# A change to a kernel

A Trainium2 kernel in raw Bass. Each change is traced through the code before it is run; then its result is given, and at the end why.

## The inputs

From the reference program:

~~~python
kernel_name = 'mk_adj_resnorm_d2_adj_r2_60d248'
~~~

The reference program's inputs, by name, type and shape:

~~~text
x: float32 [32, 256, 128]
adj: float32 [32, 256, 256]
L0_gnn_w_se: float32 [3, 128]
L0_gnn_b_se: float32 [3]
L0_gnn_conv1_w: float32 [128, 128, 1]
L0_gnn_bn1_g: float32 [128]
L0_gnn_bn1_b: float32 [128]
L0_gnn_bn1_m: float32 [128]
L0_gnn_bn1_v: float32 [128]
L0_gnn_conv2_w: float32 [128, 128, 17]
L0_gnn_bn2_g: float32 [128]
L0_gnn_bn2_b: float32 [128]
L0_gnn_bn2_m: float32 [128]
L0_gnn_bn2_v: float32 [128]
L0_gnn_w_msg: float32 [128, 128]
L0_gnn_b_msg: float32 [128]
L0_gnn_w_ih: float32 [384, 256]
L0_gnn_b_ih: float32 [384]
L0_gnn_w_hh: float32 [384, 128]
L0_gnn_b_hh: float32 [384]
L1_gnn_eps: float32 [1]
L1_gnn_W1: float32 [128, 256]
L1_gnn_b1: float32 [256]
L1_gnn_W2: float32 [256, 128]
L1_gnn_b2: float32 [128]
~~~

## The kernel

This version passes the check below. Parts that the changes do not touch are left out, as marked.

~~~python
import concourse.bass as bass
from concourse import mybir
from contextlib import ExitStack
import numpy as np
B, N, D = 32, 256, 128
TAPS = 17
HID = 256
NSE = 3
EPS = 1e-5
GB = 4
GROUPS = B // GB
P = 128
PAR = N // P
T = N // PAR
PAIRS = GB // 2
COLS = GB * N
PC = COLS // PAIRS
BLK = PC // P
PAD = (TAPS // 2) // PAR
TL = T + 2 * PAD
NM, NP_, NR = (TAPS + 1) // 2, (TAPS + 1) // 2, TAPS // 2
SLOT = {("conv1", 0): 0}
for _name, _n in (("M", NM), ("A", NP_), ("B", NR), ("hid", 3), ("nmp", 3), ("conv", 3)):
    for _k in range(_n):
        SLOT[(_name, _k)] = len(SLOT)
NSLOT = len(SLOT)
S_M, S_A, S_B, S_GATE = (SLOT[(n, 0)] for n in ("M", "A", "B", "hid"))
# ... lines 28 to 30 left out
SROWS = 96
SQ_MASK, LIN_ONE, A_MUL, A_ADD, B_MUL, B_ADD = range(6)
# ... lines 33 to 46 left out
def laid_out(a):
# ... lines 48 to 58 left out
    bn = [f[f"L0_gnn_bn{k}_{v}"] for k in (1, 2) for v in "gbmv"]
    vec = np.stack(bn + list(f["L0_gnn_b_ih"].reshape(3, P)) + list(f["L0_gnn_b_hh"].reshape(3, P))
# ... lines 61 to 72 left out
def gnn_kernel(nc, t, out):
# ... lines 74 to 76 left out
    ACT = mybir.ActivationFunctionType
    x_v = t["x"].rearrange("g d b r t -> g d (b r t)")
    adj_v = t["adj"].rearrange("g m b r q n -> g m (b r q n)")
    out_v = out.rearrange("(g h b) (t r) d -> g h t b (r d)", h=PAIRS, b=GB // PAIRS, r=PAR)
    ctx = ExitStack()
    with ctx:
        def sb(name, shape, dt=fp32):
            return ctx.enter_context(nc.sbuf_tensor(name, shape, dt))
        def sem(name):
            return ctx.enter_context(nc.semaphore(name))
        cst = sb("cst", [P, P + 6])
        ident = cst[:, 0:P]
        first_w = sb("first_w", [P, NVEC + P + SROWS])
        vec = first_w[:, 0:NVEC]
        c1raw = first_w[:, NVEC:NVEC + P]
        seraw = first_w[:, NVEC + P:NVEC + P + SROWS]
        later_w = sb("later_w", [P, P + HID + 2 * D + 2 * P])
        wmsgT = later_w[:, 0:P]
        w1raw = later_w[:, P:P + HID]
        w2 = later_w[:, P + HID:P + HID + 2 * D].rearrange("p (f d) -> p f d", d=D)
# ... lines 97 to 106 stand in the diff
        minus_half = sb("minus_half", [P, BLK])
        epst = sb("epst", [P, 2, BLK])
        diag = sb("diag", [P, P])
        wh = sb("wh", [P, NSLOT, P], f32r)
        wl = sb("wl", [P, NSLOT, P], f32r)
        w1h = sb("w1h", [P, HID], f32r)
        w1l = sb("w1l", [P, HID], f32r)
        wseh = sb("wseh", [P, SROWS], f32r)
        wsel = sb("wsel", [P, SROWS], f32r)
        xv = [sb(f"xv{i}", [P, COLS]) for i in range(2)]
        xh = [sb(f"xh{i}", [P, COLS], f32r) for i in range(2)]
        xl = [sb(f"xl{i}", [P, COLS], f32r) for i in range(2)]
        sv = sb("sv", [SROWS, PAIRS, PC])
        sA = sb("sA", [SROWS, PAIRS, PC], f32r)
        sB = sb("sB", [SROWS, PAIRS, PC], f32r)
        msgh = sb("msgh", [P, PAIRS, BLK, D], f32r)
        msgl = sb("msgl", [P, PAIRS, BLK, D], f32r)
        adjT = sb("adjT", [P, GB, PAR, N])
        amat = sb("amat", [P, GB, PAR, N])
        mh = sb("mh", [P, GB, PAR, N], f32r)
# ... lines 127 to 133 left out
        usum = sb("usum", [P, GB, PAR, T])
        pre = usum
        xch = sb("xch", [P, GB, PAR, T], f32r)
        xcl = sb("xcl", [P, GB, PAR, T], f32r)
        gbuf = sb("gbuf", [P, 3, PAIRS, PC])
        tr, tz, ghn = (gbuf[:, i, :, :] for i in range(3))
        gwork = sb("gwork", [P, 2, PAIRS, PC])
        nn, xw = gwork[:, 0, :, :], gwork[:, 1, :, :]
        stats = sb("stats", [P, 2, PAIRS, BLK, 6])
        mv = sb("mv", [P, 2, PAIRS, BLK, 2])
        rstd = sb("rstd", [P, 2, PAIRS, BLK])
        xn = sb("xn", [P, PAIRS, BLK, D])
        msg = xn
        hh = sb("hh", [P, PAIRS, PC], f32r)
        hl = sb("hl", [P, PAIRS, PC], f32r)
        tail = sb("tail", [P, (HID // P + 1) * COLS])
        hid = tail[:, 0:HID // P * COLS].rearrange("p (h f n) -> p h f n", h=PAIRS, f=HID // P)
        ot = tail[:, HID // P * COLS:].rearrange("p (h k d) -> p h k d", h=PAIRS, k=BLK)
        c2raw = tail[:, 0:TAPS * P].rearrange("p (k o) -> p k o", k=TAPS)
        msum = gwork[:, :, :, :].rearrange("p a h n -> p (a h n)")[:, 0:NM * P].rearrange("p (k o) -> p k o", k=NM)
        graw = gbuf[:, :, :, :].rearrange("p a h n -> p (a h n)")[:, 0:9 * P].rearrange("p (k o) -> p k o", k=9)
        fb = [ctx.enter_context(nc.psum_tensor(f"front{i}", [P, PC], fp32)) for i in range(2)]
        bb = [ctx.enter_context(nc.psum_tensor(f"back{i}", [P, PC], fp32)) for i in range(3)]
        cb = [ctx.enter_context(nc.psum_tensor(f"conv{i}", [P, PC], fp32)) for i in range(3)]
        count = {}
        def stage(name, per_group):
            count[name] = (sem(name), per_group)
            return name
        X_LOADED = stage("x_loaded", 16)
        ADJ_LOADED = stage("adj_loaded", 16)
        STORED = [stage(f"out{h}_stored", 16) for h in range(PAIRS)]
        XH_READY = stage("xh_ready", 2)
        XL_READY = stage("xl_ready", 2)
        C1_FULL = stage("conv1_full", 2)
        H1_READY = stage("h1_ready", 2)
        DV_READY = stage("h1_diff_ready", 2)
        STH_READY = stage("stream_high_ready", 3)
# ... lines 171 to 176 stand in the diff
        S_FULL = stage("se_full", 2)
        SV_READY = stage("sv_ready", 2)
        SW_READY = stage("sw_ready", 2)
        SHI_READY = stage("s_high_ready", 2)
        SLO_READY = stage("s_low_ready", 2)
        MSG_FULL = stage("msg_full", 2)
        MSUM_READY = stage("msg_sum_ready", 2)
        MSGH_READY = stage("msg_high_ready", 2)
        MSG_READY = stage("msg_ready", 2)
        DIST_FULL = stage("dist_full", 4)
        E_READY = stage("exp_ready", 4)
        A_READY = stage("a_ready", 4)
        AH_READY = stage("a_high_ready", 4)
        AL_READY = stage("a_low_ready", 4)
        ADJE_READY = stage("adjT_eps_ready", 4)
        ADJH_READY = stage("adj_high_ready", 4)
        ADJL_READY = stage("adj_low_ready", 4)
        NMP_FULL = stage("nmp_full", 2)
        NH_READY = stage("nmp_high_ready", 2)
        NL_READY = stage("nmp_low_ready", 2)
# ... lines 197 to 215 left out
        XN_READY = stage("xn_ready", 2)
        XNH_READY = stage("xn_high_ready", 2)
        XNL_READY = stage("xn_low_ready", 2)
        XNB_READY = stage("xnb_ready", 2)
        AGG_FULL = stage("agg_full", 2)
        HH_READY = stage("h_high_ready", 2)
        HL_READY = stage("h_low_ready", 2)
        W1_FULL = stage("w1_full", 4)
        HID_READY = stage("hid_ready", 4)
        W2_FULL = stage("w2_full", 2)
        V_READY = stage("v_ready", 2)
        OT_READY = stage("out_ready", 2)
        consts_loaded = sem("consts_loaded")
        first_loaded = sem("first_loaded")
        conv2_loaded = sem("conv2_loaded")
        gates_loaded = sem("gates_loaded")
        later_loaded = sem("later_loaded")
        exponent_set = sem("exponent_set")
        pads_zeroed = sem("pads_zeroed")
        bn_var_ready = sem("bn_var_ready")
# ... lines 236 to 243 stand in the diff
            s, per = count[name]
            v = g * per + j
            if not (isinstance(v, int) and v <= 0):
                eng.wait_ge(s, v)
        def done(ins, name):
            s, per = count[name]
            ins.then_inc(s, 16 if per == 16 else 1)
        def blocks(ap):
            return ap.rearrange("p (k c) -> p k c", c=P)
        def flat(ap):
            return ap.rearrange("p b r n -> p (b r n)")
        def full(ap):
            return ap.bitcast(fp32)
        def cols(h):
            return slice(h * PC, (h + 1) * PC)
        def gate_bank(h, k):
            return bb[(4 * h + k) % 3][:, :]
        def back_bank(n):
            return bb[n % 3][:, :]
        Y_TILE, AGG_TILE, HID_TILE, OUT_TILE = 8, 10, 12, 16
# ... lines 264 to 274 left out
        def _(sp):
# ... lines 276 to 279 left out
            def store(g):
                for h in range(PAIRS):
# ... lines 282 to 284 left out
            def prologue():
                sp.dma_start(first_w[:, :], t["first"]).then_inc(first_loaded, 16)
                load_x(0, 0)
                sp.dma_start(c2raw, t["conv2"]).then_inc(conv2_loaded, 16)
                sp.dma_start(later_w[:, :], t["later"]).then_inc(later_loaded, 16)
                load_adj(0)
                sp.dma_start(graw, t["gates"]).then_inc(gates_loaded, 16)
# ... lines 292 to 304 left out
            def last(g, u):
                store(g)
                for h in range(PAIRS):
# ... lines 308 to 310 left out
        def _(pool):
            def differences(g):
                wait(pool, H1_READY, g, 2)
                wait(pool, ST_READY[1], g - 1, 1)
                done(pool.tensor_tensor(dv[:, 0, :, :], h1[:, :, 0, :], h1[:, :, 1, :], ALU.subtract), DV_READY)
                wait(pool, ST_READY[2], g - 1, 1)
                done(pool.tensor_tensor(dv[:, 1, :, 0:TL - 1], h1[:, :, 0, 1:TL], h1[:, :, 1, 0:TL - 1],
                                        ALU.subtract), DV_READY)
            def rsqrt(k, g, h):
                wait(pool, MV[k], g, h + 1)
                done(pool.tensor_tensor(rstd[:, k, h, :], mv[:, k, h, :, 1], epst[:, k, :], ALU.add), VE[k])
                wait(pool, VE[k], g, h + 1)
                done(pool.tensor_tensor(rstd[:, k, h, :], rstd[:, k, h, :], minus_half[:, :], ALU.pow), RSTD[k])
            def residual(g, u):
                for h in range(PAIRS):
                    wait(pool, XW_READY, g, h + 1)
                    done(pool.tensor_tensor(xw[:, h, :], xw[:, h, :], xv[u][:, cols(h)], ALU.mult), XWX_READY)
            def add_b2(g, h):
                wait(pool, XN_READY, g, h + 1)
                wait(pool, STORED[h], g - 1, 16)
                done(pool.tensor_tensor(ot[:, h, :, :], xn[:, h, :, :],
                                        b2bc.unsqueeze(1).to_broadcast([P, BLK, D]), ALU.add), XNB_READY)
            def mask(g, b):
                wait(pool, E_READY, g, b + 1)
                wait(pool, ADJ_LOADED, g, 16)
                done(pool.tensor_tensor(amat[:, b, :, :], amat[:, b, :, :], adjT[:, b, :, :], ALU.mult),
                     A_READY)
            def add_diagonal(g, b):
                a = adjT[:, b, :, :].rearrange("p r n -> p (r n)")
                dg = bass.AP(a.tensor, a.offset, [a.ap[0], [N + P, PAR], [1, P]])
                wait(pool, A_READY, g, b + 1)
                done(pool.tensor_tensor(dg, dg, diag[:, :].unsqueeze(1).to_broadcast([P, PAR, P]), ALU.add), ADJE_READY)
            def adj_low(g, b):
                wait(pool, ADJH_READY, g, b + 1)
                done(pool.tensor_tensor(ml[:, b, :, :], adjT[:, b, :, :], full(mh[:, b, :, :]), ALU.subtract),
# ... lines 346 to 352 stand in the diff
                pool.memset(epst[:, 0, :], 4 * EPS).then_inc(pads_zeroed, 1)
                pool.memset(epst[:, 1, :], EPS).then_inc(pads_zeroed, 1)
                pool.wait_ge(exponent_set, 1)
                pool.wait_ge(bn_var_ready, 1)
                pool.tensor_tensor(rs[:, :], rs[:, :], minus_half[:, 0:2], ALU.pow).then_inc(bn_rsqrt_ready, 1)
                pool.wait_ge(pads_zeroed, 4)
# ... lines 359 to 365 stand in the diff
                for b in range(GB):
                    adj_low(0, b)
            def steady(s, u, front):
                gb, gm = s - 1, s
                residual(gb, 1 - u)
                rsqrt(0, gb, 0)
                rsqrt(0, gb, 1)
                add_b2(gb, 0)
                add_b2(gb, 1)
                for b in range(GB):
                    mask(gm, b)
                rsqrt(1, gb, 0)
                rsqrt(1, gb, 1)
                for b in range(GB):
                    add_diagonal(gm, b)
                if front:
                    differences(s + 1)
                for b in range(GB):
                    adj_low(gm, b)
# ... lines 385 to 394 left out
        def _(act):
            def high(dst, src, name):
                done(act.activation(dst, src, ACT.Copy), name)
            def x_high(g, u):
                wait(act, X_LOADED, g, 16)
                for h in range(PAIRS):
                    high(xh[u][:, cols(h)], xv[u][:, cols(h)], XH_READY)
            def h1_out(g, h):
# ... lines 403 to 406 left out
                done(act.activation(h1[:, 2 * h:2 * h + 2, :, PAD:PAD + T].rearrange("p b r t -> p (b r) t"),
                                    blocks(cb[h][:, :]), ACT.Relu, bias=bn[:, 2:3], scale=bn[:, 0:1]), H1_READY)
            def se_values(g, h):
                wait(act, S_FULL, g, h + 1)
                done(act.activation(sv[:, h, :], fb[h][0:SROWS, :], ACT.Identity,
                                    bias=sescale[:, 0:1], scale=cst[0:SROWS, P + SQ_MASK:P + SQ_MASK + 1]), SV_READY)
            def se_high(g, h):
                wait(act, SW_READY, g, h + 1)
                act.activation(sA[:, h, :], sv[:, h, :], ACT.Identity,
                               bias=cst[0:SROWS, P + A_ADD:P + A_ADD + 1], scale=cst[0:SROWS, P + A_MUL:P + A_MUL + 1])
                done(act.activation(sB[:, h, :], sv[:, h, :], ACT.Identity,
                                    bias=cst[0:SROWS, P + B_ADD:P + B_ADD + 1],
                                    scale=cst[0:SROWS, P + B_MUL:P + B_MUL + 1]), SHI_READY)
# ... lines 420 to 422 left out
            def msg_high(g, h):
                wait(act, MSUM_READY, g, h + 1)
                done(act.activation(msgh[:, h, :, :], msg[:, h, :, :], ACT.Relu), MSGH_READY)
            def a_high(g, b):
                wait(act, A_READY, g, b + 1)
                high(mh[:, b, :, :], amat[:, b, :, :], AH_READY)
            def adj_high(g, b):
                wait(act, NMP_FULL, g, b // 2 + 1)
                wait(act, ADJE_READY, g, b + 1)
                high(mh[:, b, :, :], adjT[:, b, :, :], ADJH_READY)
            def xn_high(g, h):
                wait(act, XN_READY, g, h + 1)
                high(hh[:, h, :], xn[:, h, :, :].rearrange("p k d -> p (k d)"), XNH_READY)
            def nmp_high(g, h):
                wait(act, NMP_FULL, g, h + 1)
                high(nmph[:, cols(h)], fb[h][:, :], NH_READY)
            def gates(g, h):
                wait(act, HN_FULL, g, h + 1)
                done(act.activation(ghn[:, h, :], gate_bank(h, 1), ACT.Identity, bias=gbias[:, 2:3], scale=0.5), GHN_READY)
                wait(act, R_FULL, g, h + 1)
                done(act.activation(tr[:, h, :], gate_bank(h, 0), ACT.Tanh, bias=gbias[:, 0:1], scale=0.5), TR_READY)
                wait(act, Z_FULL, g, h + 1)
# ... lines 445 to 457 stand in the diff
            def hidden(g, h):
                for f in range(2):
                    wait(act, W1_FULL, g, 2 * h + f + 1)
                    done(act.activation(hid[:, h, f, :], back_bank(HID_TILE + 2 * h + f), ACT.Relu,
                                        bias=vec[:, B1 + f:B1 + f + 1]), HID_READY)
            def prologue():
                act.dma_start(cst[:, :], t["consts"]).then_inc(consts_loaded, 16)
                act.wait_ge(first_loaded, 16)
                act.activation(wh[:, 0, :], c1raw, ACT.Copy)
                act.activation(wseh[:, :], seraw, ACT.Copy).then_inc(w_high, 1)
                x_high(0, 0)
# ... lines 469 to 488 stand in the diff
                for b in range(GB):
                    a_high(0, b)
                act.wait_ge(gates_loaded, 16)
                act.activation(wh[:, S_GATE:S_GATE + 9, :], graw, ACT.Copy).then_inc(w_high, 1)
                act.activation(w1h[:, :], w1raw, ACT.Copy).then_inc(w_high, 1)
                nmp_high(0, 0)
                nmp_high(0, 1)
                xconv_high(0, 0)
                h1_out(1, 0)
                h1_out(1, 1)
                for b in range(GB):
                    adj_high(0, b)
                xconv_high(0, 1)
            def steady(s, u, front):
                gb, gm, gf = s - 1, s, s + 1
                se_values(gm, 0)
                se_values(gm, 1)
                se_high(gm, 0)
                se_high(gm, 1)
                msg_high(gm, 0)
                msg_high(gm, 1)
                gates(gb, 0)
                gates(gb, 1)
                if front:
                    x_high(gf, 1 - u)
                xn_high(gb, 0)
                xn_high(gb, 1)
                exps(gm, 0)
                exps(gm, 1)
                h_high(gb, 0)
                h_high(gb, 1)
                exps(gm, 2)
# ... lines 521 to 527 left out
                xconv_high(gm, 0)
                if front:
                    h1_out(gf, 0)
                nmp_high(gm, 0)
                if front:
                    h1_out(gf, 1)
                nmp_high(gm, 1)
# ... lines 535 to 537 left out
                xconv_high(gm, 1)
# ... lines 539 to 552 left out
        def _(dve):
            def low(dst, src, hi, name):
                done(dve.tensor_tensor(dst, src, full(hi), ALU.subtract), name)
            def x_low(g, u, h):
                wait(dve, XH_READY, g, h + 1)
                low(xl[u][:, cols(h)], xv[u][:, cols(h)], xh[u][:, cols(h)], XL_READY)
            def split(g, st):
                src = (h1[:, :, 1, :], dv[:, 0, :, :], dv[:, 1, :, :])[st]
                if st == 0:
                    wait(dve, H1_READY, g, 2)
                else:
                    wait(dve, DV_READY, g, st)
                wait(dve, CONV_FULL[st], g - 1, 1)
                done(dve.tensor_copy(sth[:, st, :, :], src), STH_READY)
                wait(dve, STH_READY, g, st + 1)
                low(stl[:, st, :, :], src, sth[:, st, :, :], ST_READY[st])
            def se_rows(g, h):
                wait(dve, SV_READY, g, h + 1)
                done(dve.scalar_tensor_tensor(sv[:, h, :], fb[h][0:SROWS, :], vec[0:SROWS, BSE:BSE + 1], sv[:, h, :],
                                              ALU.add, ALU.mult), SW_READY)
            def se_low(g, h):
                wait(dve, SHI_READY, g, h + 1)
                dve.scalar_tensor_tensor(sA[0:32, h, :], sv[0:32, h, :], cst[0:32, P + A_MUL:P + A_MUL + 1],
                                         full(sA[0:32, h, :]), ALU.mult, ALU.subtract)
                done(dve.scalar_tensor_tensor(sB[64:96, h, :], sv[64:96, h, :], cst[64:96, P + B_MUL:P + B_MUL + 1],
                                              full(sB[64:96, h, :]), ALU.mult, ALU.subtract), SLO_READY)
            def messages(g, h):
                wait(dve, MSG_FULL, g, h + 1)
                wait(dve, NMP_FULL, g - 1, h + 1)
                done(dve.tensor_tensor(msg[:, h, :, :], blocks(fb[h][:, :]),
                                       bmsg.unsqueeze(1).to_broadcast([P, BLK, D]), ALU.add), MSUM_READY)
            def msg_low(g, h):
                wait(dve, MSGH_READY, g, h + 1)
                done(dve.scalar_tensor_tensor(msgl[:, h, :, :], msg[:, h, :, :], 0.0, full(msgh[:, h, :, :]),
                                              ALU.max, ALU.subtract), MSG_READY)
            def a_low(g, b):
                wait(dve, AH_READY, g, b + 1)
                low(ml[:, b, :, :], amat[:, b, :, :], mh[:, b, :, :], AL_READY)
            def nmp_low(g, h):
                wait(dve, NH_READY, g, h + 1)
                low(nmpl[:, cols(h)], fb[h][:, :], nmph[:, cols(h)], NL_READY)
            def shared_sum(g, u, par):
# ... lines 595 to 610 stand in the diff
                done(dve.scalar_tensor_tensor(ghn[:, h, :], tr[:, h, :], 1.0, ghn[:, h, :], ALU.add, ALU.mult), T1_READY)
                wait(dve, IN_FULL, g, h + 1)
                wait(dve, T1_READY, g, h + 1)
                done(dve.tensor_tensor(ghn[:, h, :], gate_bank(h, 3), ghn[:, h, :], ALU.add), T2_READY)
            def gates_end(g, h):
                wait(dve, N_READY, g, h + 1)
                done(dve.tensor_tensor(tr[:, h, :], tz[:, h, :], nn[:, h, :], ALU.mult), F_READY)
                wait(dve, XWX_READY, g, h + 1)
                wait(dve, F_READY, g, h + 1)
                done(dve.tensor_tensor(tr[:, h, :], tr[:, h, :], xw[:, h, :], ALU.add), Y2_READY)
            def norm_stats(k, g, h, src):
                for q in range(BLK):
                    last = dve.bn_stats(stats[:, k, h, q, :], src(q))
                done(last, STATS[k])
                wait(dve, STATS[k], g, h + 1)
                dve.nop(nofuse=True)
                for q in range(BLK):
                    last = dve.bn_aggr(mv[:, k, h, q, :], stats[:, k, h, q, :])
                done(last, MV[k])
            def norm_apply(k, g, h, src, dst, ready):
                wait(dve, RSTD[k], g, h + 1)
                for q in range(BLK):
                    last = dve.tensor_scalar(dst(q), src(q), mv[:, k, h, q, 0:1], rstd[:, k, h, q:q + 1],
                                             ALU.subtract, ALU.mult)
# ... lines 635 to 643 left out
            def xn_low(g, h):
                wait(dve, XNH_READY, g, h + 1)
                low(hl[:, h, :], xn[:, h, :, :].rearrange("p k d -> p (k d)"), hh[:, h, :], XNL_READY)
            def h_low(g, h):
                wait(dve, HH_READY, g, h + 1)
                low(hl[:, h, :], back_bank(AGG_TILE + h), hh[:, h, :], HL_READY)
            def out_stats(g, h):
# ... lines 651 to 653 left out
                done(dve.tensor_tensor(row, back_bank(OUT_TILE + h), row, ALU.add), V_READY)
# ... lines 655 to 657 left out
                norm_apply(1, g, h, lambda q: ot[:, h, q, :], lambda q: ot[:, h, q, :], OT_READY)
            def prologue():
                n = [0]
                def link(ins):
                    n[0] += 1
                    ins.then_inc(prep_chain, 1)
                    dve.wait_ge(prep_chain, n[0])
                def w_low_part(dst, src, hi, k):
                    dve.wait_ge(w_high, k)
                    dve.tensor_tensor(dst, src, full(hi), ALU.subtract).then_inc(w_low, 1)
                dve.wait_ge(first_loaded, 16)
                dve.tensor_scalar(rs[:, 0:1], vec[:, BN1_V:BN1_V + 1], EPS, None, ALU.add)
                dve.tensor_scalar(rs[:, 1:2], vec[:, BN2_V:BN2_V + 1], EPS, None, ALU.add).then_inc(bn_var_ready, 1)
                dve.wait_ge(w_high, 1)
                dve.tensor_tensor(wsel[:, :], seraw, full(wseh[:, :]), ALU.subtract)
                w_low_part(wl[:, 0, :], c1raw, wh[:, 0, :], 1)
                dve.wait_ge(bn_rsqrt_ready, 1)
                for k in range(2):
                    c = 3 * k
                    link(dve.tensor_tensor(bn[:, c:c + 1], rs[:, k:k + 1], vec[:, 4 * k:4 * k + 1], ALU.mult))
# ... lines 678 to 687 stand in the diff
                link(dve.tensor_tensor(gbias[:, 0:3], vec[:, BIH:BIH + 3], vec[:, BHH:BHH + 3], ALU.add))
                link(dve.tensor_scalar(gbias[:, 0:2], gbias[:, 0:2], 0.5, None, ALU.mult))
# ... lines 690 to 721 stand in the diff
                x_low(1, 1, 1)
# ... lines 723 to 730 stand in the diff
                xconv_low(0, 0)
                split(1, 0)
                pre_sum(0, 1)
                split(1, 1)
                xconv_low(0, 1)
                split(1, 2)
            def steady(s, u, front):
                gb, gm, gf = s - 1, s, s + 1
                se_rows(gm, 0)
                se_rows(gm, 1)
                messages(gm, 0)
                messages(gm, 1)
                se_low(gm, 0)
                se_low(gm, 1)
                msg_low(gm, 0)
                msg_low(gm, 1)
                gates(gb, 1 - u, 0)
                gates_end(gb, 0)
                gates(gb, 1 - u, 1)
                y_stats(gb, 0)
                gates_end(gb, 1)
                y_apply(gb, 0)
                y_stats(gb, 1)
# ... lines 754 to 765 left out
                pre_sum(gm, 0)
# ... lines 767 to 775 left out
                if front:
                    split(gf, 0)
                pre_sum(gm, 1)
                if front:
                    split(gf, 1)
                xconv_low(gm, 1)
                if front:
                    split(gf, 2)
# ... lines 784 to 794 left out
                h_low(g, 0)
                h_low(g, 1)
                out_stats(g, 0)
                out_stats(g, 1)
                out_apply(g, 0)
                out_apply(g, 1)
            run(dve, prologue, steady, last)
        @block.tensor
        def _(pe):
            def products(bank, terms, first=True, last=True):
                todo = [(a, b) for (ah, al, bh, bl) in terms for (a, b) in ((ah, bh), (ah, bl), (al, bh))]
                for k, (a, b) in enumerate(todo):
                    ins = pe.matmul(bank, a, b, start=first and k == 0, stop=last and k == len(todo) - 1)
                return ins
            def weights(name, k):
                i = SLOT[(name, k)]
                return wh[:, i, :], wl[:, i, :]
            def taps(g, st, k0, k1):
                n = (NM, NP_, NR)[st]
# ... lines 814 to 820 stand in the diff
                for k in range(k0, k1):
                    ins = products(bank, [weights("MAB"[st], k) + (sth[:, st, :, k:k + T], stl[:, st, :, k:k + T])],
                                   first=k == 0, last=k == n - 1)
# ... lines 824 to 830 stand in the diff
                wait(pe, NL_READY, g - 1, h + 1)
                wait(pe, XL_READY, g, h + 1)
                done(products(fb[h][0:SROWS, :], [(wseh[:, :], wsel[:, :], xh[u][:, cols(h)], xl[u][:, cols(h)])]), S_FULL)
            def messages(g, u, h):
                wait(pe, SW_READY, g, h + 1)
                for q in range(BLK):
                    ins = pe.matmul(fb[h][:, q * P:(q + 1) * P], xv[u][:, h * PC + q * P:h * PC + (q + 1) * P], wmsgT,
                                    start=True, stop=True)
                done(ins, MSG_FULL)
            def distances(g, b):
                if b < 2:
                    wait(pe, MSUM_READY, g, b + 1)
                else:
                    wait(pe, E_READY, g, b - 1)
                wait(pe, SLO_READY, g, b // 2 + 1)
                h, o = b // 2, (b % 2) * N
                for rm in range(PAR):
                    ins = pe.matmul(fb[b % 2][:, rm * N:(rm + 1) * N], sA[:, h, o + rm * P:o + (rm + 1) * P],
                                    sB[:, h, o:o + N], start=True, stop=True)
                done(ins, DIST_FULL)
            def gather(bank, lhs, rhs):
                for b in range(2):
                    ins = products(bank[:, b * N:(b + 1) * N], [lhs(b, rm) + rhs(b, rm) for rm in range(PAR)])
                return ins
# ... lines 855 to 860 left out
            def gates(g, u, h):
                xx = (xh[u][:, cols(h)], xl[u][:, cols(h)])
                nm = (nmph[:, cols(h)], nmpl[:, cols(h)])
                xc = (xch[:, 2 * h:2 * h + 2, :, :].rearrange("p b r t -> p (b r t)"),
                      xcl[:, 2 * h:2 * h + 2, :, :].rearrange("p b r t -> p (b r t)"))
# ... lines 866 to 876 left out
                if h == 0:
                    wait(pe, XCL_READY, g, 2)
# ... lines 879 to 884 left out
            def y_transpose(g, h):
                wait(pe, (GHN_READY, TZ_READY)[h], g, 2)
                wait(pe, Y2_READY, g, h + 1)
                for q in range(BLK):
                    ins = pe.transpose(back_bank(Y_TILE + h)[:, q * P:(q + 1) * P], tr[:, h, q * P:(q + 1) * P], ident)
                done(ins, Y_FULL)
            def aggregate(g, h):
                if h == 0:
                    wait(pe, T2_READY, g, 2)
                wait(pe, XNL_READY, g, h + 1)
                wait(pe, ADJL_READY, g, 2 * h + 2)
                block = lambda b, rm: slice((2 * b + rm) * P, (2 * b + rm + 1) * P)
                done(gather(back_bank(AGG_TILE + h), lambda b, rm: (hh[:, h, block(b, rm)], hl[:, h, block(b, rm)]),
                            lambda b, rm: (mh[:, 2 * h + b, rm, :], ml[:, 2 * h + b, rm, :])), AGG_FULL)
            def mlp1(g, h):
                for f in range(2):
                    wait(pe, ((XN_READY, HL_READY), (HL_READY, HID_READY))[h][f], g, 2 - f)
                    wait(pe, HL_READY, g, h + 1)
                    done(products(back_bank(HID_TILE + 2 * h + f),
                                  [(w1h[:, f * P:(f + 1) * P], w1l[:, f * P:(f + 1) * P], hh[:, h, :], hl[:, h, :])]), W1_FULL)
            def mlp2(g, h):
                wait(pe, HID_READY, g, 2 * h + 2)
                for q in range(BLK):
                    for f in range(2):
                        ins = pe.matmul(back_bank(OUT_TILE + h)[:, q * P:(q + 1) * P], hid[:, h, f, q * P:(q + 1) * P],
                                        w2[:, f, :], start=f == 0, stop=f == 1)
# ... lines 911 to 931 stand in the diff
                taps(0, A, 4, 6)
# ... lines 933 to 949 stand in the diff
                embed(gm, u, 1)
                taps(gm, M, 0, 7)
                messages(gm, u, 0)
                messages(gm, u, 1)
                gates(gb, ub, 0)
                gates(gb, ub, 1)
                y_transpose(gb, 0)
                taps(gm, M, 7, NM)
                taps(gm, A, 0, 3)
                y_transpose(gb, 1)
                taps(gm, A, 3, 8)
                distances(gm, 0)
                distances(gm, 1)
                aggregate(gb, 0)
                taps(gm, A, 8, NP_)
                taps(gm, B_, 0, 1)
                aggregate(gb, 1)
                distances(gm, 2)
                distances(gm, 3)
                mlp1(gb, 0)
                taps(gm, B_, 1, 2)
                mlp1(gb, 1)
                mlp2(gb, 0)
                taps(gm, B_, 2, 3)
                mlp2(gb, 1)
                if front:
                    conv1(gf, ub, 0)
                nmp(gm, 0)
                if front:
                    conv1(gf, ub, 1)
                taps(gm, B_, 3, 4)
                nmp(gm, 1)
                taps(gm, B_, 4, NR)
# ... lines 983 to 1012 left out
~~~

## The check

Each version is built for the chip and then run in the instruction-level simulator with its race detector on. The run must end, and the outputs must be finite and agree with the reference within bounds. A version can fail by a data race, a semaphore race, a deadlock, NaN or inf, wrong values, a read of memory that it has not written, or a refusal by the build. The simulator fills memory that was never written with NaN and refuses most reads of bytes that still belong to an earlier tile.

## Change 1, to the kernel above

~~~diff
--- before.py
+++ after.py
@@ -97,10 +97,8 @@
         bmsg = later_w[:, P + HID + 2 * D:2 * P + HID + 2 * D]
         b2bc = later_w[:, 2 * P + HID + 2 * D:3 * P + HID + 2 * D]
         rs = sb("rs", [P, 2])
-        ones = sb("ones", [P, P])
+        one = sb("one", [P, 1])
         three = sb("three", [P, 1])
-        bn2_diag = sb("bn2_diag", [P, P])
-        bn2_row = sb("bn2_row", [P, P])
         bn = sb("bn", [P, 6])
         gbias = sb("gbias", [P, 4])
         sescale = sb("sescale", [SROWS, 1])
@@ -171,6 +169,7 @@
         ST_READY = [stage(f"stream{n}_ready", 1) for n in "MAB"]
         CONV_FULL = [stage(f"conv{n}_full", 1) for n in "MAB"]
         U_READY = stage("usum_ready", 2)
+        XSUM_READY = stage("xconv_sum_ready", 2)
         PRE_READY = stage("pre_ready", 2)
         XCH_READY = stage("xconv_high_ready", 2)
         XCL_READY = stage("xconv_low_ready", 2)
@@ -236,8 +235,7 @@
         bn_rsqrt_ready = sem("bn_rsqrt_ready")
         bn_ready = sem("bn_ready")
         prep_chain = sem("prep_chain")
-        bn2_row_full = sem("bn2_row_full")
-        w_scaled = sem("w_scaled")
+        tap_sums = sem("tap_sums")
         w_high = sem("w_high")
         w_low = sem("w_low")
         def wait(eng, name, g, j):
@@ -346,7 +344,7 @@
                      ADJL_READY)
             def prologue():
                 pool.memset(minus_half[:, :], -0.5).then_inc(exponent_set, 1)
-                pool.memset(ones[:, :], 1.0).then_inc(exponent_set, 1)
+                pool.memset(one[:, :], 1.0)
                 pool.memset(three[:, :], 3.0)
                 pool.memset(h1[:, :, :, :], 0.0).then_inc(pads_zeroed, 1)
                 pool.memset(dv[:, :, :, :], 0.0).then_inc(pads_zeroed, 1)
@@ -359,7 +357,7 @@
                 differences(0)
                 for b in range(GB):
                     mask(0, b)
-                pool.wait_ge(bn_ready, 4)
+                pool.wait_ge(bn_ready, 3)
                 for b in range(GB):
                     add_diagonal(0, b)
                 differences(1)
@@ -445,13 +443,12 @@
                 done(act.activation(tz[:, h, :], gate_bank(h, 2), ACT.Tanh, bias=gbias[:, 1:2], scale=0.5), TZ_READY)
                 wait(act, TZ_READY, g, h + 1)
                 done(act.activation(xw[:, h, :], tz[:, h, :], ACT.Identity, bias=three[:, 0:1]), XW_READY)
-                act.activation(tz[:, h, :], tz[:, h, :], ACT.Identity, bias=ones[:, 0:1], scale=-1.0)
+                act.activation(tz[:, h, :], tz[:, h, :], ACT.Identity, bias=one[:, 0:1], scale=-1.0)
                 wait(act, T2_READY, g, h + 1)
                 done(act.activation(nn[:, h, :], ghn[:, h, :], ACT.Tanh, bias=gbias[:, 3:4]), N_READY)
             def xconv_high(g, par):
                 wait(act, PRE_READY, g, par + 1)
-                high_relu = act.activation(xch[:, :, par, :], pre[:, :, par, :], ACT.Relu)
-                done(high_relu, XCH_READY)
+                high(xch[:, :, par, :], pre[:, :, par, :], XCH_READY)
             def h_high(g, h):
                 wait(act, AGG_FULL, g, h + 1)
                 high(hh[:, h, :], back_bank(AGG_TILE + h), HH_READY)
@@ -469,20 +466,21 @@
                 act.wait_ge(pads_zeroed, 4)
                 act.wait_ge(bn_ready, 1)
                 h1_out(0, 0)
+                act.wait_ge(tap_sums, 1)
+                act.activation(wh[:, S_M:S_M + 3, :], msum[:, 0:3, :], ACT.Copy).then_inc(w_high, 1)
                 h1_out(0, 1)
-                act.wait_ge(w_scaled, 1)
-                act.activation(wh[:, S_M:S_M + NM, :], msum, ACT.Copy).then_inc(w_high, 1)
-                act.wait_ge(bn_ready, 4)
-                for h in range(PAIRS):
-                    se_values(0, h)
-                act.wait_ge(w_scaled, 2)
+                for k in (3, 6):
+                    act.wait_ge(tap_sums, k // 3 + 1)
+                    act.activation(wh[:, S_M + k:S_M + k + 3, :], msum[:, k:k + 3, :], ACT.Copy).then_inc(w_high, 1)
+                act.wait_ge(bn_ready, 3)
+                se_values(0, 0)
+                se_values(0, 1)
                 act.activation(wh[:, S_A:S_A + NP_, :], c2raw[:, 0:TAPS:2, :], ACT.Copy).then_inc(w_high, 1)
-                for h in range(PAIRS):
-                    se_high(0, h)
+                se_high(0, 0)
+                se_high(0, 1)
+                act.activation(wh[:, S_B:S_B + NR, :], c2raw[:, 1:TAPS:2, :], ACT.Copy).then_inc(w_high, 1)
                 msg_high(0, 0)
                 msg_high(0, 1)
-                act.wait_ge(w_scaled, 3)
-                act.activation(wh[:, S_B:S_B + NR, :], c2raw[:, 1:TAPS:2, :], ACT.Copy).then_inc(w_high, 1)
                 for b in range(GB):
                     exps(0, b)
                 x_high(1, 1)
@@ -595,16 +593,18 @@
                 wait(dve, CONV_FULL[0], g, 1)
                 xs = xv[u][:, :].rearrange("p (b r t) -> p b r t", b=GB, r=PAR)
                 m = cb[0][:, :].rearrange("p (b t) -> p b t", t=T)
-                done(dve.tensor_tensor(usum[:, :, par, :], m, xs[:, :, par, :], ALU.add), U_READY)
+                done(dve.scalar_tensor_tensor(usum[:, :, par, :], m, bn[:, 3:4], xs[:, :, par, :], ALU.mult, ALU.add),
+                     U_READY)
             def pre_sum(g, par):
                 wait(dve, CONV_FULL[1 + par], g, 1)
                 wait(dve, U_READY, g, par + 1)
                 done(dve.scalar_tensor_tensor(pre[:, :, par, :], cb[1 + par][:, :].rearrange("p (b t) -> p b t", t=T),
-                                              bn[:, 5:6], usum[:, :, par, :], ALU.add, ALU.add), PRE_READY)
+                                              bn[:, 3:4], usum[:, :, par, :], ALU.mult, ALU.add), XSUM_READY)
+                wait(dve, XSUM_READY, g, par + 1)
+                done(dve.tensor_scalar(pre[:, :, par, :], pre[:, :, par, :], bn[:, 5:6], 0.0, ALU.add, ALU.max), PRE_READY)
             def xconv_low(g, par):
                 wait(dve, XCH_READY, g, par + 1)
-                done(dve.scalar_tensor_tensor(xcl[:, :, par, :], pre[:, :, par, :], 0.0, full(xch[:, :, par, :]),
-                                              ALU.max, ALU.subtract), XCL_READY)
+                low(xcl[:, :, par, :], pre[:, :, par, :], xch[:, :, par, :], XCL_READY)
             def gates(g, u, h):
                 wait(dve, GHN_READY, g, h + 1)
                 wait(dve, TR_READY, g, h + 1)
@@ -678,10 +678,9 @@
                     link(dve.tensor_tensor(bn[:, c + 1:c + 2], bn[:, c:c + 1], vec[:, 4 * k + 2:4 * k + 3], ALU.mult))
                     ins = dve.tensor_tensor(bn[:, c + 2:c + 3], vec[:, 4 * k + 1:4 * k + 2], bn[:, c + 1:c + 2], ALU.subtract)
                 ins.then_inc(bn_ready, 1)
-                dve.wait_ge(consts_loaded, 16)
-                dve.tensor_scalar(bn2_diag[:, :], ident, bn[:, 3:4], None, ALU.mult).then_inc(bn_ready, 1)
                 x_low(0, 0, 0)
                 x_low(0, 0, 1)
+                dve.wait_ge(consts_loaded, 16)
                 link(dve.scalar_tensor_tensor(sescale[:, :], vec[0:SROWS, BSE:BSE + 1],
                                               cst[0:SROWS, P + SQ_MASK:P + SQ_MASK + 1],
                                               cst[0:SROWS, P + LIN_ONE:P + LIN_ONE + 1], ALU.mult, ALU.add))
@@ -690,32 +689,31 @@
                 dve.tensor_scalar(gbias[:, 2:3], vec[:, BHH + 2:BHH + 3], 0.5, None, ALU.mult)
                 dve.tensor_copy(gbias[:, 3:4], vec[:, BIH + 2:BIH + 3]).then_inc(bn_ready, 1)
                 dve.scalar_tensor_tensor(diag[:, :], ident, vec[:, EPS1:EPS1 + 1], ident, ALU.mult, ALU.add).then_inc(bn_ready, 1)
-                dve.wait_ge(bn2_row_full, 1)
-                dve.tensor_copy(bn2_row[:, :], cb[2][:, 0:P])
                 dve.wait_ge(conv2_loaded, 16)
-                dve.tensor_tensor(msum[:, 0:NM - 1, :], c2raw[:, 0:TAPS - 1:2, :], c2raw[:, 1:TAPS:2, :], ALU.add)
-                link(dve.tensor_copy(msum[:, NM - 1, :], c2raw[:, TAPS - 1, :]))
-                scale = bn2_row[:, :].unsqueeze(1)
-                dve.tensor_tensor(msum[:, :, :], msum[:, :, :], scale.to_broadcast([P, NM, P]), ALU.mult).then_inc(w_scaled, 1)
+                for k in range(0, NM, 3):
+                    n = min(3, NM - 1 - k)
+                    ins = dve.tensor_tensor(msum[:, k:k + n, :], c2raw[:, 2 * k:2 * (k + n):2, :],
+                                            c2raw[:, 2 * k + 1:2 * (k + n):2, :], ALU.add)
+                    if n < 3:
+                        ins = dve.tensor_copy(msum[:, NM - 1, :], c2raw[:, TAPS - 1, :])
+                    ins.then_inc(tap_sums, 1)
+                w_low_part(wl[:, S_M:S_M + 3, :], msum[:, 0:3, :], wh[:, S_M:S_M + 3, :], 2)
                 split(0, 0)
-                w_low_part(wl[:, S_M:S_M + NM, :], msum, wh[:, S_M:S_M + NM, :], 2)
+                w_low_part(wl[:, S_M + 3:S_M + 6, :], msum[:, 3:6, :], wh[:, S_M + 3:S_M + 6, :], 3)
+                w_low_part(wl[:, S_M + 6:S_M + NM, :], msum[:, 6:NM, :], wh[:, S_M + 6:S_M + NM, :], 4)
                 se_rows(0, 0)
                 se_rows(0, 1)
-                dve.tensor_tensor(c2raw[:, 0:TAPS:2, :], c2raw[:, 0:TAPS:2, :], scale.to_broadcast([P, NP_, P]),
-                                  ALU.mult).then_inc(w_scaled, 1)
+                w_low_part(wl[:, S_A:S_A + NP_, :], c2raw[:, 0:TAPS:2, :], wh[:, S_A:S_A + NP_, :], 5)
+                split(0, 1)
+                se_low(0, 0)
                 dve.wait_ge(later_loaded, 16)
                 messages(0, 0)
                 messages(0, 1)
-                split(0, 1)
-                w_low_part(wl[:, S_A:S_A + NP_, :], c2raw[:, 0:TAPS:2, :], wh[:, S_A:S_A + NP_, :], 3)
-                dve.tensor_tensor(c2raw[:, 1:TAPS:2, :], c2raw[:, 1:TAPS:2, :], scale.to_broadcast([P, NR, P]),
-                                  ALU.mult).then_inc(w_scaled, 1)
-                se_low(0, 0)
                 se_low(0, 1)
                 msg_low(0, 0)
                 msg_low(0, 1)
                 split(0, 2)
-                w_low_part(wl[:, S_B:S_B + NR, :], c2raw[:, 1:TAPS:2, :], wh[:, S_B:S_B + NR, :], 4)
+                w_low_part(wl[:, S_B:S_B + NR, :], c2raw[:, 1:TAPS:2, :], wh[:, S_B:S_B + NR, :], 6)
                 shared_sum(0, 0, 0)
                 shared_sum(0, 0, 1)
                 x_low(1, 1, 0)
@@ -723,8 +721,8 @@
                 for b in range(GB):
                     a_low(0, b)
                 dve.wait_ge(gates_loaded, 16)
-                w_low_part(wl[:, S_GATE:S_GATE + 9, :], graw, wh[:, S_GATE:S_GATE + 9, :], 5)
-                w_low_part(w1l[:, :], w1raw, w1h[:, :], 6)
+                w_low_part(wl[:, S_GATE:S_GATE + 9, :], graw, wh[:, S_GATE:S_GATE + 9, :], 7)
+                w_low_part(w1l[:, :], w1raw, w1h[:, :], 8)
                 nmp_low(0, 0)
                 nmp_low(0, 1)
                 pre_sum(0, 0)
@@ -814,7 +812,7 @@
                 if k0 == 0:
                     wait(pe, ST_READY[st], g, 1)
                     if st == 2:
-                        wait(pe, PRE_READY, g - 1, 2)
+                        wait(pe, XSUM_READY, g - 1, 2)
                     else:
                         wait(pe, H1_READY, g, st + 1)
                 bank = cb[st][:, :].rearrange("p (b t) -> p b t", t=T)
@@ -824,7 +822,7 @@
                 if k1 == n:
                     done(ins, CONV_FULL[st])
             def conv1(g, u, h):
-                wait(pe, U_READY, g - 1, 2) if h == 0 else wait(pe, PRE_READY, g - 1, 1)
+                wait(pe, U_READY, g - 1, 2) if h == 0 else wait(pe, XSUM_READY, g - 1, 1)
                 wait(pe, XL_READY, g, h + 1)
                 done(products(cb[h][:, :], [weights("conv1", 0) + (xh[u][:, cols(h)], xl[u][:, cols(h)])]), C1_FULL)
             def embed(g, u, h):
@@ -911,21 +909,21 @@
                 done(ins, W2_FULL)
             M, A, B_ = 0, 1, 2
             def prologue():
-                pe.wait_ge(exponent_set, 2)
-                pe.wait_ge(bn_ready, 2)
-                pe.matmul(cb[2][:, 0:P], ones[:, :], bn2_diag[:, :], start=True, stop=True).then_inc(bn2_row_full, 1)
                 pe.wait_ge(w_low, 1)
                 conv1(0, 0, 0)
                 conv1(0, 0, 1)
                 embed(0, 0, 0)
                 embed(0, 0, 1)
                 pe.wait_ge(w_low, 2)
-                taps(0, M, 0, 4)
+                taps(0, M, 0, 3)
+                pe.wait_ge(w_low, 3)
+                taps(0, M, 3, 6)
                 pe.wait_ge(later_loaded, 16)
                 messages(0, 0, 0)
                 messages(0, 0, 1)
-                taps(0, M, 4, NM)
-                pe.wait_ge(w_low, 3)
+                pe.wait_ge(w_low, 4)
+                taps(0, M, 6, NM)
+                pe.wait_ge(w_low, 5)
                 taps(0, A, 0, 4)
                 distances(0, 0)
                 distances(0, 1)
@@ -933,17 +931,16 @@
                 distances(0, 2)
                 distances(0, 3)
                 taps(0, A, 6, NP_)
-                pe.wait_ge(w_low, 4)
-                taps(0, B_, 0, 2)
+                pe.wait_ge(w_low, 6)
+                taps(0, B_, 0, 3)
                 nmp(0, 0)
-                taps(0, B_, 2, 4)
+                taps(0, B_, 3, 4)
+                conv1(1, 1, 0)
+                taps(0, B_, 4, 5)
+                conv1(1, 1, 1)
                 nmp(0, 1)
-                taps(0, B_, 4, 6)
-                conv1(1, 1, 0)
-                taps(0, B_, 6, 7)
-                conv1(1, 1, 1)
-                taps(0, B_, 7, NR)
-                pe.wait_ge(w_low, 6)
+                taps(0, B_, 5, NR)
+                pe.wait_ge(w_low, 8)
             def steady(s, u, front):
                 gb, gm, gf, ub = s - 1, s, s + 1, 1 - u
                 embed(gm, u, 0)
~~~

### Trace

1. The hunks, in order.
 - SBUF: `ones` [P,P], `bn2_diag` and `bn2_row` go; `one` [P,1] comes.
 - Semaphores: `XSUM_READY` (2 per group) and `tap_sums` come; `bn2_row_full` and `w_scaled` go.
 - Pool prologue: `memset(one)` has no increment; the diagonal wait is `bn_ready` 3.
 - ACT: `one` is the bias in `gates`; `xconv_high` becomes a copy; the M weights are copied in three parts, with the B copy moved ahead of `msg_high`.
 - DVE: `shared_sum` and `pre_sum` scale by `bn[:, 3:4]`; an add/max follows; `xconv_low` becomes a plain low part; the prologue is reordered.
 - PE: `taps` on cb[2] and `conv1` on cb[1] wait on `XSUM_READY`; the row-broadcast matmul goes; the prologue is reordered around `conv1(1, 1, h)` and `nmp(0, h)`.

2. `one`: is it written before ACT reads it? Pool issues `memset(one)` before the four memsets that raise `pads_zeroed`, and ACT does `act.wait_ge(pads_zeroed, 4)` in its prologue. Pool's cores each run their share in order, and an instruction completes only when all eight have finished. The later increments therefore cover `one`. `exponent_set` now reaches 1, and the printed Pool wait asks for 1.

3. `bn_ready`: the increments are the bn loop (1), the `gbias` copy (2) and `diag` (3). ACT waits 1 for `h1_out` and 3 before `se_values`; Pool waits 3 before `add_diagonal`. The old value 4 appears in no printed line. `consts_loaded` is waited on before `sescale`, the first DVE use of `cst` after the move.

4. Tap sums, with NM = 9. For k=0, n=3: `c2raw` 0,2,4 plus 1,3,5. For k=3: 6,8,10 plus 7,9,11. For k=6, n=min(3,2)=2: 12,14 plus 13,15, then slot 8 copies tap 16. That gives three increments; ACT waits 1, 2, 3. All nine slots are written before they are copied.

5. `w_high` order on ACT: 1 conv1/se, 2, 3, 4 for M, 5 A, 6 B, 7 gates, 8 w1. The DVE `w_low_part` arguments are 1, 2, 3, 4, 5, 6, 7, 8 in the same order. PE waits 1, 2, 3, 4, 5, 6, 8 and never reads a slot early: taps 0–3 after 2, 3–6 after 3, 6–9 after 4. ACT's A and B copies read `c2raw` after `tap_sums`, which follows DVE's `conv2_loaded` wait.

6. Arithmetic. cb holds output channels on partitions, so `m * bn[:,3] + x`, then `cb[1+par] * bn[:,3] + usum`, then `+ bn[:,5]` and max 0 equals the former scaled weights with Relu. `xch` copies that and `xcl` subtracts it. Each new DVE instruction has at most one PSUM tensor, and `bn` is a pointer scalar. The in-place read after write is closed by `wait(dve, XSUM_READY, g, par + 1)`.

7. Bank release. The cb[1] read ends at the first `XSUM_READY` of the group and the cb[2] read at the second. `conv1` h=1 writes cb[1] after value 1 of g-1, and B taps write cb[2] after value 2. The later add/max reads only SBUF, so no bank conflict arises.

8. Early prologue progress. PE `conv1(0,0,*)` and both `embed` calls run after `w_low` 1. ACT `h1_out(0,0)` then releases the first M copy. DVE takes `w_low` 2, `split(0,0)`, 3, 4 and `se_rows`; PE `messages` gets `SW_READY`. DVE takes A (5), `split(0,1)` and `se_low(0,0)`, then `messages` with `MSG_FULL` already given. ACT's B copy waits for nothing further and `msg_high` follows. `distances(0,2)` needs `E_READY` 1 and `SLO_READY` 2, both reachable. DVE then gives `w_low` 6. The line of waits closes up to here.

9. Late prologue on PE, new order: `taps(0,B_,0,3)`, `nmp(0,0)`, `taps(0,B_,3,4)`, `conv1(1,1,0)`, `taps(0,B_,4,5)`, `conv1(1,1,1)`, `nmp(0,1)`, `taps(0,B_,5,NR)`. What do the moved conv1 calls wait on?
 - `conv1(1,1,0)`: `wait(pe, U_READY, 0, 2)`, value 2. DVE runs `shared_sum(0,0,0)` and `(0,0,1)` right after `w_low` 6, and they need only `CONV_FULL[0]`. `XL_READY` 1 of g=1 comes from `x_low(1,1,0)`, which follows. Reachable.
 - `conv1(1,1,1)`: `wait(pe, XSUM_READY, g - 1, 1)` with g=1, so v = 0*2 + 1 = 1, a real wait. It needs `pre_sum(0,0)`.

10. When does DVE reach `pre_sum(0,0)`? Its order is `a_low(0,b)`, `w_low_part` 7 and 8, `nmp_low(0, 0)`, `nmp_low(0, 1)`, then `pre_sum(0, 0)`. `nmp_low(0,1)` does `wait(dve, NH_READY, 0, 2)`. `NH_READY` 2 comes from ACT `nmp_high(0,1)`, which does `wait(act, NMP_FULL, 0, 2)`. The body of `nmp` is left out, but `NMP_FULL` counts 2 per group and `nmp_high(g, h)` reads the bank that `nmp(g, h)` fills, so the second increment belongs to `nmp(0,1)`. On PE that call is issued after `conv1(1,1,1)`.

11. Is the cycle broken by another source? `XSUM_READY` is raised only in `pre_sum`. TensorE can pull only LDWEIGHTS ahead, and matmuls keep program order, so `nmp(0,1)` cannot pass the blocked `conv1`. The cycle is PE `XSUM_READY` ≥ 1 → DVE `NH_READY` ≥ 2 → ACT `NMP_FULL` ≥ 2 → PE. Before the change `nmp(0,1)` stood ahead of both conv1 calls, which broke it.

12. The steady trips also place `conv1(gf, ub, 1)` before `nmp(gm, 1)`. The DVE lines around `pre_sum(gm, 0)` there are partly left out, but the prologue stops first.

13. Weighing: no race or wrong value was found earlier in the printed lines, and the reordered semaphore counts agree. The cycle in steps 9 to 11 occurs on every schedule in the prologue. The run is expected to stop with PE, DVE and ACT waiting on each other.

Verdict before the run: it deadlocks (chance of passing: 3 in 100).

### Result

The version deadlocked.

~~~text
DeadlockException: Deadlock detected!
simulate(): machine quiescent with 8 timeline(s) still parked — deadlock:
  Core 0: ACT waits for PE, PE waits for DVE, DVE waits for ACT.
  The program has branches, so an instruction said to be still to come may never run.
  Core 0: ACT is stuck at I-673 (Activation, kernel.py:395): nmp_full (Sem138) is 1 and must be >= 2. PE I-2590 (Matmult, kernel.py:805) would add 1, but comes 16 instructions after I-2572, where PE is stuck; 10 more instructions would add to it.
  Core 0: PE is stuck at I-2572 (EventSemaphore, just before kernel.py:805): xconv_sum_ready (Sem117) is 0 and must be >= 1. DVE I-1396 (TensorScalarPtr, kernel.py:601) would add 1, but comes 2 instructions after I-1393, where DVE is stuck; 11 more instructions would add to it.
  Core 0: DVE is stuck at I-1393 (TensorTensor, kernel.py:553): nmp_high_ready (Sem139) is 1 and must be >= 2. ACT I-673 (Activation, kernel.py:395) would add 1, but ACT is stuck at it; 10 more instructions would add to it.
  Core 0: SP is stuck at I-61 (DMACopy, kernel.py:277): adj_low_ready (Sem137) is 0 and must be >= 4. PL I-216 (TensorTensor, kernel.py:343) would add 1, but comes 3 instructions after I-211, where PL is stuck; 23 more instructions would add to it.
  Core 0: PL is stuck at I-211 (EventSemaphore, just before kernel.py:313): h1_ready (Sem107) is 2 and must be >= 4. ACT I-679 (Activation, kernel.py:405) would add 1, but comes 3 instructions after I-673, where ACT is stuck; 9 more instruc
~~~

## Trying a fix

Steps 9 to 11 found this cycle: PE I-2572 is `conv1(1, 1, 1)` wanting `xconv_sum_ready` 1, DVE I-1393 is `nmp_low(0, 1)` wanting `nmp_high_ready` 2, and ACT I-673 is `nmp_high(0, 1)` wanting `nmp_full` 2. SP and PL wait downstream; the message is cut at PL.

~~~diff
--- before.py
+++ after.py
@@ -938,6 +938,6 @@
                 conv1(1, 1, 0)
                 taps(0, B_, 4, 5)
+                nmp(0, 1)
                 conv1(1, 1, 1)
-                nmp(0, 1)
                 taps(0, B_, 5, NR)
                 pe.wait_ge(w_low, 8)
~~~

With `nmp(0, 1)` issued first, `nmp_high(0, 1)`, `nmp_low(0, 1)` and `pre_sum(0, 0)` can follow, and `conv1(1, 1, 1)` gets its count. B taps resume with k0 = 5, so they add no wait. No count or allocation changes. The steady order kept its old dependence on `pre_sum(gm, 0)` and likely runs. The main risk is a later fault in left-out lines that the first stop hid. Chance of passing: 88 in 100.

The patched version passed the check.

The run confirms that swapping `nmp(0, 1)` with `conv1(1, 1, 1)` removes the deadlock in the simulator; the patched version was not run on a chip. It cures the fault and drops no wait. The change's prologue order is given up for this pair only. No order is added beyond need, since `pre_sum(0, 0)` already stood behind `nmp_low(0, 1)`. The forecast's "likely runs" rested on left-out steady lines; the pass shows that they run.

## Why change 1 failed

A matmul, or an ACT or DVE instruction, cannot run past a blocked one on its own queue. The Trainium skill's "TensorE: Matmul & The Clock Gate" page gives matmuls program order, and ACT and DVE strict FIFO, so by that page a chip would hang too; this was not run. Before the change `nmp(0, 1)` was issued ahead of both `conv1(1, 1, h)` calls, so the same DVE and ACT order was harmless.

The trace in hindsight. The trace's forecast of a deadlock was right, and steps 9 to 11 decided it.

Step 10 rested on a left-out body, that of `nmp`. The message settles that doubt, since it names the PE instruction that would raise `nmp_full` and places it behind the one where PE is stuck. Step 8's claim that progress holds until the late prologue agrees with where PE stopped.

Step 12 left the steady order open because DVE lines around `pre_sum(gm, 0)` are missing. The failing run stopped before reaching it. The patched version leaves that PE order alone and passes, so no deadlock arises there in the simulator.

To carry over. When a call is moved ahead of another on one engine's queue, take each wait of the moved call and trace its producer's queue backwards, to see whether the producer, or anything ahead of it, needs the call that was overtaken, directly or through another engine's queue.
